# A change to a kernel

A Trainium2 kernel in raw Bass. Each change is traced through the code before it is run; then its result is given, and at the end why.

## The inputs

From the reference program:

~~~python
kernel_name = 'mk_gnn_preln_d1_gnn_r64_d209f4'
_drawn_inputs = setup_inputs
def setup_inputs(seed: int=0):
    np.random.seed(seed)
    _w = jnp.asarray
    def _rec_inputs():
        import jax
        import jax.numpy as jnp
        _gk = jax.random.key(seed)
        x = -0.0001126 + 1 * jax.random.normal(jax.random.fold_in(_gk, 1), (50000, 256), jnp.float32)
        src = jax.random.randint(jax.random.fold_in(_gk, 2), (12500,), 0, 50000, jnp.int32)
        dst = jax.random.randint(jax.random.fold_in(_gk, 3), (12500,), 0, 50000, jnp.int32)
        _o = jnp.argsort(dst, stable=True)
        src = src[_o]
        dst = dst[_o]
        edge_type_8 = jax.random.randint(jax.random.fold_in(_gk, 12), (12500,), 0, 8, jnp.int32)
        return (x, src, dst, edge_type_8)
    x, src, dst, edge_type_8 = _rec_inputs()
    def _L0_gnn_setup():
        import jax, jax.numpy as jnp
        import numpy as np
        N = 30000
        E = 9375
        FIN = 256
        FOUT = 256
        R = 8
        key = jax.random.key(seed)
        ks = jax.random.split(key, 6)
        x = jax.random.normal(ks[0], (N, FIN), dtype=jnp.float32)
        W = jax.random.normal(ks[1], (R, FIN, FOUT), dtype=jnp.float32) * (1.0 / np.sqrt(FIN))
        W_root = jax.random.normal(ks[2], (FIN, FOUT), dtype=jnp.float32) * (1.0 / np.sqrt(FIN))
        bias = jax.random.normal(ks[3], (FOUT,), dtype=jnp.float32) * 0.01
        edge_index = jax.random.randint(ks[4], (2, E), 0, N, dtype=jnp.int64)
        edge_type = jax.random.randint(ks[5], (E,), 0, R, dtype=jnp.int64)
        return {'x': x, 'W': W, 'W_root': W_root, 'bias': bias, 'edge_index': edge_index, 'edge_type': edge_type}
    _L0_gnn_all = _L0_gnn_setup()
    _L0_gnn_in = {k: v for k, v in _L0_gnn_all.items() if k in ('W', 'W_root', 'bias')}
    del _L0_gnn_all
    return {'x': x, 'src': src, 'dst': dst, 'edge_type_8': edge_type_8, 'L0_gnn_W': _L0_gnn_in['W'], 'L0_gnn_W_root': _L0_gnn_in['W_root'], 'L0_gnn_bias': _L0_gnn_in['bias']}
def setup_inputs(seed=0):
    import zlib
    import numpy as np
    out = dict(_drawn_inputs(seed))
    spreads = {}
    factors = {'L0_gnn_bias': 8.0}
    for name, (base, spread) in spreads.items():
        noise = np.random.default_rng([zlib.crc32(name.encode()), seed]).standard_normal(out[name].shape)
        drawn = base * np.exp(spread * noise) if base else spread * noise
        out[name] = jnp.asarray(drawn.astype(out[name].dtype))
    for name, factor in factors.items():
        out[name] = (out[name] * factor).astype(out[name].dtype)
    return out
~~~

## The kernel

This version passes the check below. Parts that the changes do not touch are left out, as marked.

~~~python
import math
from contextlib import ExitStack
import concourse.bass as bass
from concourse import mybir
F32 = mybir.dt.float32
F32R = mybir.dt.float32r
BF16 = mybir.dt.bfloat16
I32 = mybir.dt.int32
ALU = mybir.AluOpType
ACT = mybir.ActivationFunctionType
AX_X = mybir.AxisListType.X
P = 128
DENSE, PAIRS = 4, 2
XRING = 9
MSLOTS, MTILES = 5, 6
ASLOTS, ATILES = 7, 4
PSLOTS = 4
# ... lines 18 to 23 left out
RING = 2 * SORT_BLOCKS
# ... lines 25 to 39 left out
class Job:
    def __init__(self, n, step, pair, dense, number, k, split, b, seeded, copied):
        self.b, self.seeded = b, seeded
        self.copied = not dense and step.kind == MSG and pair in COPIED
        self.n, self.step, self.pair, self.dense, self.split, self.k = n, step, pair, dense, split, k
        self.d = number if dense else None
        self.e = None if dense or self.copied else number - copied
        self.c = copied
        self.agg = not dense and step.kind == AGG
        self.tile = None if dense else step.nth * step.edge_tiles + 2 * pair
class Step:
    def __init__(self, plan, s):
        self.s = s
        self.kind = max(k for k in range(7) if plan.first[k] <= s)
        self.nth = s - plan.first[self.kind]
        self.xslot, self.x_landed = s % XRING, 16 * (s // XRING + 1)
        self.edge_tiles = {MSG: MTILES, AGG: ATILES}.get(self.kind, 0)
        self.tiles = DENSE + self.edge_tiles
        ring = {MSG: MSLOTS, AGG: ASLOTS}.get(self.kind, 1)
        self.slot, self.turn = self.nth % ring, self.nth // ring
        self.gx = MTILES * self.slot
        self.gm = AGG_M[self.slot % ASLOTS]
class Plan:
    def __init__(self, n, f, e, r):
# ... lines 64 to 70 stand in the diff
        assert self.BLOCKS % SORT_BLOCKS == 0
        lengths = [PRE_STEPS, self.BLOCKS // SORT_BLOCKS, LINK_STEPS, self.TILES // MTILES, BRIDGE_STEPS,
                   self.BLOCKS // ATILES]
        lengths.append(self.STEPS - sum(lengths))
        assert min(lengths) > 0
        self.first = [sum(lengths[:k]) for k in range(len(lengths) + 1)]
        self.steps = [Step(self, s) for s in range(self.STEPS)]
        self.jobs, dense, edges, split, seeds, copied = [], 0, 0, 0, 0, 0
        for st in self.steps:
            st.jobs, count = [], [0, 0]
            whole = st.kind in (LINK, BRIDGE) and st.s + 2 >= self.first[st.kind + 1]
            for c in ORDER.get(st.kind, "DD"):
# ... lines 83 to 85 left out
                halves = not is_dense or pair in SPLIT[st.kind] and not whole
                j = Job(len(self.jobs), st, pair, is_dense, dense if is_dense else edges, split, halves,
                        seeds, is_dense and pair in SEEDED[st.kind], copied)
                copied += j.copied
                dense, edges, split = dense + is_dense, edges + (not is_dense), split + halves
                seeds += j.seeded
# ... lines 92 to 97 left out
def build(nc, x, src, dst, etype, W, W_root, bias, out):
    N, F = x.shape
    R = W.shape[0]
    E = src.shape[0]
    KC = F // P
    pl = Plan(N, F, E, R)
    BLOCK, BLOCKS, TILES, STEPS = pl.BLOCK, pl.BLOCKS, pl.TILES, pl.STEPS
    SORT0, LINK0, MSG0, BRIDGE0, AGG0, ROOT0 = (pl.first[k] for k in (SORT, LINK, MSG, BRIDGE, AGG, ROOT))
    COLS = TILES + BLOCKS
# ... lines 107 to 110 left out
    assert F == 2 * P and PAD + 1 < (1 << 16) and TILES <= P and BLOCKS <= P and R == 1 << TYPE_BITS
    ctx = ExitStack()
    with ctx:
        def sb(name, shape, dt=F32):
            return ctx.enter_context(nc.sbuf_tensor(name, shape, dt))
        early = ExitStack()
        taken = [0]
        def pre(name, shape, dt=F32):
            taken[0] += cdiv(math.prod(shape[1:]) * (2 if dt == BF16 else 4), 64) * 64
            return early.enter_context(nc.sbuf_tensor(name, shape, dt))
        def ps(name, shape, dt=F32):
# ... lines 122 to 128 stand in the diff
        wr_b = sb("wr_b", [P, KC, F], F32R)
        ident = sb("ident", [P, P])
        eps = sb("eps", [P, 1])
        warm = sb("warm", [P, 1])
# ... lines 133 to 139 stand in the diff
        midx = sb("midx", [P, BLOCKS], I32)
        oidx = sb("oidx", [P, BLOCKS], I32)
        packs_i = sb("packs_i", [1, MSTEPS], I32)
        need_i = sb("need_i", [1, 2, BLOCKS], I32)
# ... lines 144 to 150 stand in the diff
        nmean = [sb(f"nmean{u}", [P, DENSE + MTILES]) for u in range(4)]
        h = [sb(f"h{v}", [P, 2, F]) for v in range(2)]
        whole = ExitStack()
        hT = [whole.enter_context(nc.sbuf_tensor(f"hT{v}", [P, 2 * KC, P], F32)) for v in range(2)]
        whole.close()
        hT_a = [sb(f"hT_a{v}", [P, 2 * KC, P], F32R) for v in range(2)]
        hT_b = [sb(f"hT_b{v}", [P, 2 * KC, P], F32R) for v in range(2)]
        lanes = pre("lanes", [P, RING, P])
        tiles1 = pre("tiles1", [P, RING, TILES])
        under_sort = taken[0]
        upper = pre("upper", [P, P])
        ones = pre("ones", [P, P])
        iota_i = pre("iota_i", [P, P], I32)
        iota_f = pre("iota_f", [P, P])
        line_i = pre("line_i", [P, 1], I32)
        line_f = pre("line_f", [P, 1])
        types_i = pre("types_i", [P, R], I32)
# ... lines 168 to 174 stand in the diff
        rows = pre("rows", [BLOCKS, P])
        rowt = pre("rowt", [BLOCKS, P])
        rowe = pre("rowe", [BLOCKS, P])
        rowx = pre("rowx", [BLOCKS, P])
        rowo = pre("rowo", [BLOCKS, P])
        rowg = pre("rowg", [BLOCKS, P])
        onehot = pre("onehot", [BLOCKS, FLAT + 1])
        notfirst = pre("notfirst", [BLOCKS, FLAT + 2])
        rank = pre("rank", [BLOCKS, FLAT + 1])
        back = pre("back", [BLOCKS, FLAT + 1])
        total = pre("total", [P, 8, R])
        total_i = pre("total_i", [P, 2, R], I32)
        rowp = pre("rowp", [BLOCKS, P])
        rowp_i = pre("rowp_i", [BLOCKS, 3, P], I32)
# ... lines 189 to 195 left out
        tile_type = pre("tile_type", [1, TILES])
        packs = pre("packs", [1, 2, TILES // 2])
# ... lines 198 to 202 left out
        w_a = pre("w_a", [P, KC * R * F], F32R)
        w_b = pre("w_b", [P, KC * R * F], F32R)
        early.close()
        orow = sb("orow", [P, BLOCKS, F])
        ROW = 4 * F
# ... lines 208 to 212 left out
        psT = [ps(f"psT{v}", [P, 2 * KC, P]) for v in range(2)]
        psO = [ps(f"psO{v}", [P, 2, F]) for v in range(PSLOTS)]
# ... lines 215 to 217 left out
        s_pool = sem("s_pool")
# ... lines 219 to 226 left out
        s_ltype = sem("s_ltype")
        s_lsrc = sem("s_lsrc")
        s_ldst = sem("s_ldst")
# ... lines 230 to 253 left out
        inv_ready = sem("inv_ready")
        nm_ready = sem("nm_ready")
        ln_ready = sem("ln_ready")
        normed = sem("normed")
        turned = sem("turned")
        hT_ready = sem("hT_ready")
        hb_ready = sem("hb_ready")
        wa_ready = sem("wa_ready")
        wb_ready = sem("wb_ready")
        prods = sem("prods")
        joins = sem("joins")
# ... lines 265 to 270 stand in the diff
        s_ready = sem("s_ready")
        carry = sem("carry")
        rows_out = sem("rows_out")
        s_scat = sem("s_scat")
        block = ctx.enter_context(nc.Block())
        def node_rows(t, st):
            r0 = min(st.s * pl.GROUP, LASTROW)
            return t[r0:r0 + pl.GROUP, :].rearrange("(p j) f -> p (j f)", p=P)
        def flat(t):
            return t[:, :, :].rearrange("p a b -> p (a b)")
        def by_type(t):
# ... lines 282 to 284 left out
        def read_out(eng, j):
            if j.dense:
# ... lines 287 to 291 left out
        def edges_done(eng, st):
            wait(eng, fin_c, max([j.c + 1 for j in st.jobs if j.copied], default=0))
            wait(eng, fin_e, max([j.e + 1 for j in st.jobs if not j.dense and not j.copied], default=0))
        def part(c):
            wide = KC * R * F // WPARTS
            return slice(c * wide, (c + 1) * wide)
        def edge_x(st, q):
            if st.kind == MSG:
                return gs[:, st.gx + 2 * q:st.gx + 2 * q + 2, :]
            b = place(st.nth * ATILES + 2 * q)
            return orow[:, b:b + 2, :]
        @block.sync
        def _(sp):
            LAST = pl.FULL - 1
            TAIL = E - (BLOCK * LAST - 1)
            def load_list(row, lst, width, signal):
                body = bass.AP(tensor=lst.tensor, offset=BLOCK - 1, ap=[[BLOCK, LAST - 1], [1, width]])
                sp.dma_start(row[1:LAST, 0:width], body).then_inc(signal, 16)
                sp.dma_start(row[0:1, 1:width], lst[0:width - 1].rearrange("(a c) -> a c", a=1)).then_inc(signal, 16)
                sp.dma_start(row[LAST:LAST + 1, 0:TAIL],
                             lst[E - TAIL:E].rearrange("(a c) -> a c", a=1)).then_inc(signal, 16)
            def load_x(s):
                sp.dma_start(flat(xr[s % XRING]), node_rows(x, pl.step(s))).then_inc(x_in[s % XRING], 16)
            sp.wait_ge(s_fill, 1)
            b1 = bias.rearrange("(a c) -> a c", a=1)
# ... lines 317 to 325 stand in the diff
                sp.dma_start(bias_two[:, t, :], b1.broadcast_to([P, F])).then_inc(s_btwo, 16)
            load_x(5)
            for k in range(KC):
                sp.dma_start(w_sb[:, k * R * F:(k + 1) * R * F].rearrange("p (r o) -> p r o", r=R),
# ... lines 330 to 339 stand in the diff
                if st.s + XRING < STEPS:
                    load_x(st.s + XRING)
            for st in pl.steps:
                sp.wait_ge(fin_d, PAIRS * (st.s + 1))
                if st.s == STEPS - 1:
                    relay(pl.step(st.s - 1))
                sp.dma_start(node_rows(out, st), flat(xr[st.xslot])).then_inc(x_out[st.xslot], 16)
                if st.kind == MSG:
                    edges_done(sp, st)
                    sp.dma_start(msgs[st.nth * MTILES * P:(st.nth + 1) * MTILES * P, :].rearrange("(k p) f -> p k f", k=MTILES),
                                 gs[:, st.gx:st.gx + MTILES, :]).then_inc(m_out[st.slot], 16)
# ... lines 351 to 358 stand in the diff
                    edges_done(sp, st)
                    spread_dst(pl.step(st.s + 2))
                if 0 < st.s < STEPS - 1:
                    relay(pl.step(st.s - 1))
            relay(pl.step(STEPS - 1))
        @block.gpsimd
        def _(pool):
            G = nc.gpsimd
            G.memset(bias3[:, :], 0.0).then_inc(s_fill, 1)
            G.memset(rowt_i[:, :], R).then_inc(s_fill, 1)
            G.memset(rows_i[:, :], 0).then_inc(s_fill, 1)
            G.memset(rowd_i[:, :], PAD).then_inc(s_fill, 1)
# ... lines 371 to 390 stand in the diff
                    wait(pool, s_perm, b + 1 - RING)
                    G.tensor_scalar(lanes[:, b % RING, :], iota_f[:, :], coll[:, b:b + 1], None,
                                    ALU.is_equal).then_inc(s_lane, 1)
            pool.wait_ge(s_tile, BLOCKS // BATCH)
            for c in range(WPARTS):
                pool.wait_ge(s_rounded, c + 1)
                G.tensor_tensor(w_b[:, part(c)], w_sb[:, part(c)], w_a[:, part(c)].bitcast(F32),
                                ALU.subtract).then_inc(s_halved, 1)
            def gather_x(st):
                for k in range(MTILES):
                    c = st.nth * MTILES + k
                    G.indirect_dma_start(
                        out=gs[:, st.gx + k, :], out_offset=None, in_=x[:, :],
                        in_offset=bass.IndirectOffsetOnAxis(ap=gidx[:, c:c + 1], axis=0)).then_inc(g_in[st.slot], 16)
            def gather_block(b):
                G.indirect_dma_start(
                    out=orow[:, place(b), :], out_offset=None, in_=x[:, :],
                    in_offset=bass.IndirectOffsetOnAxis(ap=gidx[:, TILES + b:TILES + b + 1], axis=0)
                ).then_inc(a_in[b // ATILES], 16)
            def gather_m(st):
                for k in range(ATILES):
                    c = st.nth * ATILES + k
                    G.indirect_dma_start(
                        out=gs[:, st.gm + k, :], out_offset=None, in_=msgs[:, :],
# ... lines 415 to 417 left out
            for s in range(MSG0, BRIDGE0):
                st = pl.step(s)
                wait(pool, m_out[st.slot], 16 * st.turn)
                gather_x(st)
                if st.nth == AHEAD0 - 1:
                    pool.wait_ge(s_turned, 3)
                    pool.sem_inc(fetches, 1)
                if st.nth >= AHEAD0:
                    for b in range(AHEAD * (st.nth - AHEAD0), AHEAD * (st.nth + 1 - AHEAD0)):
                        gather_block(b)
# ... lines 428 to 433 stand in the diff
            for t in range(ASLOTS):
                gather_m(pl.step(AGG0 + t))
            pool.wait_ge(s_need, 1)
            pool.wait_ge(s_weights, 1)
            edges_done(pool, pl.step(BRIDGE0 - 1))
            pool.sem_inc(fetches, 1)
            for s in range(AGG0, ROOT0):
                if s >= AGG0 + 1 and s - 1 + ASLOTS < ROOT0:
                    edges_done(pool, pl.step(s - 1))
                    pool.sem_inc(fetches, 1)
                    gather_m(pl.step(s - 1 + ASLOTS))
                for b in range(fetched, min(fetched + ATILES, BLOCKS)):
                    gather_block(b)
                fetched = min(fetched + ATILES, BLOCKS)
            for b in range(pl.FULL):
                if b % ATILES == 0:
                    edges_done(pool, pl.step(AGG0 + b // ATILES))
                steps_needed = G.value_load(need_i[0:1, 1, b:b + 1], min_val=1, max_val=STEPS)
                pool.wait_ge(rows_out, steps_needed)
                pool.sem_inc(fetches, 1)
                G.indirect_dma_start(
# ... lines 455 to 458 left out
        def _(act):
            A = nc.scalar
            A.dma_start(flat(xr[0]), node_rows(x, pl.step(0))).then_inc(x_in[0], 16)
# ... lines 462 to 464 left out
            def deviations(st):
                n, u = st.tiles, st.s % 2
                act.wait_ge(stats, st.s + 1)
                A.activation(std[u][:, 0:n], raw[u][:, 0:n, 2], ACT.Sqrt, scale=1.0 / F,
                             bias=eps[:, 0:1]).then_inc(std_ready, 1)
            def norm(j):
# ... lines 471 to 474 left out
                for c in range(2):
                    t = 2 * j.pair + c
                    rows1 = xr[st.xslot][:, t, :] if j.dense else edge_x(st, j.pair)[:, c, :]
                    t += 0 if j.dense else DENSE
                    ins = A.activation(h[j.n % 2][:, c, :], rows1, ACT.Relu,
                                       scale=rstd[u][:, t:t + 1], bias=nmean[u][:, t:t + 1])
                ins.then_inc(normed, 1)
# ... lines 482 to 486 left out
            def carry_on(j, c):
# ... lines 488 to 490 left out
                to = pl.step(AGG0 + b // ATILES)
                if b % ATILES == 0:
                    act.wait_ge(m_in[to.slot], 16 * ATILES * (to.turn + 1))
                act.wait_ge(joins, b)
                A.activation(gs[0:1, to.gm + b % ATILES, :], psO[j.n % PSLOTS][0:1, c, :], ACT.Copy).then_inc(carry, 1)
            def seed(j):
                if not j or not j.seeded:
# ... lines 498 to 501 left out
                A.activation(psO[j.n % PSLOTS][:, :, :], bias_two[:, :, :], ACT.Copy).then_inc(seeds, 1)
            def take_message(j):
                if j and j.copied:
                    act.wait_ge(prods, j.n + 1)
                    A.activation(edge_x(j.step, j.pair), psO[j.n % PSLOTS][:, :, :], ACT.Copy).then_inc(fin_c, 1)
            def round_weights(c):
                act.wait_ge(s_w, 16 * KC)
# ... lines 509 to 515 left out
            for st in pl.steps:
                after_edges = st.s > 0 and pl.step(st.s - 1).kind in EDGES
                nxt, far = pl.step(st.s + 1), pl.step(st.s + 2)
                if after_edges and st.kind not in EDGES:
                    deviations(nxt)
                for i, j in enumerate(st.jobs):
                    for back_by in (2, 1):
                        old = pl.job(j.n - 1 - back_by)
                        if old and old.agg:
# ... lines 525 to 530 left out
                    if i == 0 and after_edges and st.kind in EDGES:
                        deviations(nxt)
                if far and st.kind not in EDGES:
                    deviations(far)
                if st.kind == SORT and st.nth < WPARTS:
                    round_weights(st.nth)
        @block.vector
        def _(dve):
            V = nc.vector
            chain, pe_done = [0], [0]
            def link(ins):
                chain[0] += 1
                ins.then_inc(s_c, 1)
                dve.wait_ge(s_c, chain[0])
# ... lines 545 to 547 left out
            def to_pe(ins):
                ins.then_inc(s_pv, 1)
            def bn(st, pairs):
                for q in pairs:
                    if q == 0:
                        dve.wait_ge(x_in[st.xslot], st.x_landed)
                    if q == PAIRS:
                        if st.kind == MSG:
                            dve.wait_ge(g_in[st.slot], 16 * MTILES * (st.turn + 1))
                        else:
                            dve.wait_ge(a_in[st.nth], 16 * ATILES)
                    rows2 = xr[st.xslot][:, 2 * q:2 * q + 2, :] if q < PAIRS else edge_x(st, q - PAIRS)
                    ins = V.bn_stats(raw[st.s % 2][:, 2 * q:2 * q + 2, :].rearrange("p t c -> p (t c)"),
                                     rows2.rearrange("p t f -> p f t"))
                    if q == st.tiles // 2 - 1:
                        ins.then_inc(stats, 1)
            def scales(st):
# ... lines 565 to 568 left out
                ins = V.scalar_tensor_tensor(out=nmean[u][:, 0:n], in0=raw[st.s % 2][:, 0:n, 1], scalar=-1.0,
                                             in1=rstd[u][:, 0:n], op0=ALU.mult, op1=ALU.mult)
                if st.kind == AGG:
                    ins.then_inc(nm_ready, 1)
                    dve.wait_ge(nm_ready, st.nth + 1)
                    V.memset(rstd[u][0:1, DENSE:n], 0.0)
                    ins = V.memset(nmean[u][0:1, DENSE:n], 0.0)
                ins.then_inc(ln_ready, 1)
# ... lines 577 to 586 left out
            def take_types():
                dve.wait_ge(s_ltype, 48)
                link(V.tensor_copy(rowt[:, :], rowt_i[:, :]))
                link(V.memset(rowt[:, 0:1], float(R)))
                tb = rowt[:, :].rearrange("b (a j) -> b a j", a=1).broadcast_to([BLOCKS, R, P])
                yb = types[0:BLOCKS, :].rearrange("b (r a) -> b r a", a=1).broadcast_to([BLOCKS, R, P])
                link(V.tensor_tensor(by_type(onehot), tb, yb, ALU.is_equal))
            def rank_types():
                link(V.tensor_tensor_scan(rank[:, 0:FLAT], notfirst[:, 0:FLAT], onehot[:, 0:FLAT], 0.0, ALU.mult, ALU.add))
                to_pe(V.tensor_copy(total[0:BLOCKS, 0, :], by_type(rank)[:, :, P - 1]))
            def type_starts():
                from_pe()
                link(V.tensor_scalar(total[:, 1, :], psP[:, 16:16 + R], float(P - 1), None, ALU.add))
# ... lines 600 to 602 left out
                link(V.tensor_tensor_scan(total[:, 3, :], ones[:, 0:R], total[:, 2, :], 0.0, ALU.mult, ALU.add))
                link(V.tensor_tensor(total[:, 4, :], total[:, 3, :], total[:, 2, :], ALU.subtract))
                link(V.scalar_tensor_tensor(out=total[0:BLOCKS, 5, :], in0=total[0:BLOCKS, 4, :], scalar=float(P),
                                            in1=psP[0:BLOCKS, 0:R], op0=ALU.mult, op1=ALU.add))
                link(V.tensor_scalar(total[0:BLOCKS, 5, :], total[0:BLOCKS, 5, :], -1.0, None, ALU.add))
            def places():
                ob = total[0:BLOCKS, 5, :].rearrange("b (r a) -> b r a", a=1).broadcast_to([BLOCKS, R, P])
                link(V.tensor_tensor(by_type(rank), by_type(rank), ob, ALU.add))
                link(V.tensor_tensor(rank[:, 0:FLAT], rank[:, 0:FLAT], onehot[:, 0:FLAT], ALU.mult))
            def own_places():
                link(V.tensor_reduce(rowp[:, :], by_type(rank).rearrange("b r j -> b j r"), AX_X, ALU.add))
                link(V.tensor_copy(rowp_i[:, 0, :], rowp[:, :]))
                link(V.tensor_scalar(rowp_i[:, 1, :], rowp_i[:, 0, :], P - 1, None, ALU.bitwise_and))
                link(V.tensor_scalar(rowp_i[:, 2, :], rowp_i[:, 0, :], 7, None, ALU.arith_shift_right))
            def take_sources():
                dve.wait_ge(s_lsrc, 48)
                link(V.tensor_copy(rows[:, :], rows_i[:, :]))
                link(V.tensor_scalar(rowpad[:, :], rowt[:, :], float(R), float(BIG), ALU.is_ge, ALU.mult))
            def split_places():
                link(V.tensor_copy(rowpf[:, 0, :], rowp_i[:, 1, :]))
                link(V.tensor_tensor(rowpf[:, 1, :], rowp_i[:, 2, :], rowpad[:, :], ALU.add))
                to_pe(V.memset(rowpf[:, 1, 0:1], float(BIG)))
# ... lines 625 to 630 left out
            def one_hot_tiles(c):
                for b in range(c * BATCH, (c + 1) * BATCH):
                    wait(dve, s_perm, b + 1 - RING)
                    if lanes_on_dve(c):
                        V.tensor_scalar(lanes[:, b % RING, :], iota_f[:, :], coll[:, b:b + 1], None, ALU.is_equal)
                    ins = V.tensor_scalar(tiles1[:, b % RING, :], iota_f[:, 0:TILES], colq[:, b:b + 1], cols_[:, b:b + 1],
                                          ALU.is_equal, ALU.mult)
                ins.then_inc(s_tile, 1)
            def take_sorted():
                dve.wait_ge(s_perm, BLOCKS)
                V.tensor_copy(gidx[:, 0:TILES], psR[:, 0:TILES]).then_inc(s_gidx, 1)
# ... lines 642 to 646 left out
            def pack_types():
                from_pe()
                link(V.tensor_copy(tile_type[:, :], psP[0:1, 0:TILES]))
                two = tile_type[:, :].rearrange("a (q t) -> a t q", t=2)
                link(V.scalar_tensor_tensor(out=packs[:, 0, :], in0=two[:, 1, :], scalar=float(R), in1=two[:, 0, :],
                                            op0=ALU.mult, op1=ALU.add))
                three = packs[:, 0, :].rearrange("a (q t) -> a t q", t=3)
                part = packs[:, 1, 0:MSTEPS]
                link(V.scalar_tensor_tensor(out=part, in0=three[:, 2, :], scalar=float(R * R), in1=three[:, 1, :],
                                            op0=ALU.mult, op1=ALU.add))
                link(V.scalar_tensor_tensor(out=part, in0=part, scalar=float(R * R), in1=three[:, 0, :],
                                            op0=ALU.mult, op1=ALU.add))
# ... lines 659 to 665 stand in the diff
            def destination_rows():
                link(V.tensor_tensor(rowx[:, :], rowd[:, 0:P], rowd[:, 1:P + 1], ALU.is_equal))
# ... lines 668 to 673 stand in the diff
                V.tensor_copy(gidx[:, TILES:COLS], psP[:, 0:BLOCKS]).then_inc(s_turned, 1)
                V.tensor_copy(midx[:, :], psP[:, BLOCKS:2 * BLOCKS]).then_inc(s_turned, 1)
                V.tensor_copy(oidx[:, :], psP[:, 2 * BLOCKS:3 * BLOCKS]).then_inc(s_turned, 1)
                link(V.tensor_copy(cold[:, :], psP[:, 3 * BLOCKS:4 * BLOCKS]))
            def same_rows():
                sb8 = rowx[:, 0:P - 1].rearrange("b (a j) -> b a j", a=1).broadcast_to([BLOCKS, R, P - 1])
                link(V.tensor_copy(by_type(notfirst)[:, :, 1:P], sb8))
                link(V.memset(onehot[:, FLAT:FLAT + 1], 0.0))
                link(V.memset(by_type(notfirst)[:, :, 1:2], 1.0))
            def forward_runs(half):
                c = slice(half * FLAT // 2, (half + 1) * FLAT // 2)
                link(V.tensor_tensor_scan(rank[:, c], notfirst[:, c], onehot[:, c], 0.0, ALU.mult, ALU.add))
# ... lines 686 to 689 left out
            def backward_high():
                link(V.tensor_tensor_scan(back[:, FLAT:FLAT // 2:-1], notfirst[:, FLAT + 1:FLAT // 2 + 1:-1],
                                          onehot[:, FLAT:FLAT // 2:-1], 0.0, ALU.mult, ALU.add))
            def backward_low():
                link(V.tensor_tensor_scan(back[:, FLAT // 2::-1], notfirst[:, FLAT // 2 + 1:0:-1],
                                          onehot[:, FLAT // 2::-1], 0.0, ALU.mult, ALU.add))
            def run_ends():
                link(V.tensor_copy(link_col[:, 0, :], by_type(rank)[:, :, P - 1]))
                link(V.tensor_copy(link_col[:, 1, :], by_type(back)[:, :, 1]))
                link(V.tensor_copy(link_col[:, 2, :], rowx[:, 0:1].broadcast_to([BLOCKS, R])))
                to_pe(V.tensor_tensor(link_col[:, 3, :], rowd[:, 1:2].broadcast_to([BLOCKS, R]),
                                      rowd[:, P - 1:P].broadcast_to([BLOCKS, R]), ALU.is_equal))
# ... lines 702 to 706 left out
            def join_blocks():
# ... lines 708 to 710 left out
                link(V.tensor_tensor(fa[:, 1:B], jn[:, 1:B], wh[:, 0:B - 1], ALU.mult))
                link(V.tensor_tensor(fc[:, 1:B], jn[:, 1:B], tl[:, 0:B - 1], ALU.mult))
                link(V.tensor_tensor(ga[:, 0:B - 1], jn[:, 1:B], wh[:, 1:B], ALU.mult))
                link(V.tensor_tensor(gc[:, 0:B - 1], jn[:, 1:B], hd[:, 1:B], ALU.mult))
            def carry_counts():
                fa, fc, ga, gc, cf, cb = (carry_row[:, c, :] for c in range(6))
                link(V.tensor_tensor_scan(cf, fa, fc, 0.0, ALU.mult, ALU.add))
                to_pe(V.tensor_tensor_scan(cb[:, ::-1], ga[:, ::-1], gc[:, ::-1], 0.0, ALU.mult, ALU.add))
# ... lines 719 to 729 left out
            def own_counts():
                link(V.tensor_tensor(rank[:, 0:FLAT], rank[:, 0:FLAT], onehot[:, 0:FLAT], ALU.mult))
# ... lines 732 to 742 left out
            def take_weights():
                from_pe()
                link(V.tensor_copy(wcol[:, :], psP[:, 0:BLOCKS]))
# ... lines 746 to 750 left out
            def steps_stored():
                link(V.tensor_scalar(need[:, 0, :], need[:, 0, :], float(LASTROW), None, ALU.is_ge))
                link(V.tensor_copy(need[:, 1, :], need_i[:, 1, :]))
                link(V.tensor_tensor(need[:, 1, :], need[:, 1, :], need[:, 0, :], ALU.add))
                link(V.tensor_scalar(need[:, 1, :], need[:, 1, :], 1.0, float(STEPS), ALU.add, ALU.min))
                V.tensor_copy(need_i[:, 1, :], need[:, 1, :]).then_inc(s_need, 1)
            msg_tasks = {(0, 4): take_destinations, (1, 4): destination_rows, (2, 4): destination_columns,
                         (3, 4): same_rows, (4, 3): forward_low, (4, 4): forward_high,
                         (5, 3): backward_high, (5, 4): backward_low, (6, 3): clear_carries, (6, 4): run_ends,
                         (7, 3): take_ends, (7, 4): join_blocks, (8, 4): carry_counts,
                         (9, 3): forward_joined, (9, 4): forward_high, (10, 3): take_carried,
                         (10, 4): backward_high, (11, 3): backward_low, (11, 4): both_ways, (12, 4): own_counts,
# ... lines 763 to 773 stand in the diff
                    dve.wait_ge(hT_ready, j.n + 1)
                    wait(dve, prods, j.n - 1)
                    V.tensor_tensor(hT_b[j.n % 2][:, :, :], psT[j.n % 2][:, :, :], hT_a[j.n % 2][:, :, :].bitcast(F32),
                                    ALU.subtract).then_inc(hb_ready, 1)
            def finish(j):
                st, v = j.step, j.n % PSLOTS
                if j.copied:
                    return
                if j.dense:
                    dve.wait_ge(prods, j.n + 1)
                    rows2 = xr[st.xslot][:, 2 * j.pair:2 * j.pair + 2, :]
                    V.scalar_tensor_tensor(out=rows2, in0=psO[v][:, :, :], scalar=0.0, in1=rows2,
                                           op0=ALU.max, op1=ALU.add).then_inc(fin_d, 1)
                elif st.kind == MSG:
                    dve.wait_ge(prods, j.n + 1)
                    V.tensor_copy(edge_x(st, j.pair), psO[v][:, :, :]).then_inc(fin_e, 1)
                else:
                    if j.tile + 2 < BLOCKS:
                        dve.wait_ge(carry, j.tile + 3)
                    else:
                        dve.wait_ge(joins, BLOCKS)
# ... lines 795 to 807 stand in the diff
                nxt, far = pl.step(st.s + 1), pl.step(st.s + 2)
                after_edges = st.s > 0 and pl.step(st.s - 1).kind in EDGES
                if st.s == AGG0:
                    dve.wait_ge(m_in[st.slot], 16 * ATILES)
                    V.memset(gs[0:1, st.gm, :], 0.0).then_inc(carry, 1)
                if st.kind in EDGES:
                    pieces = iter(all_pairs(far))
                    for i, j in enumerate(st.jobs):
                        last = i == len(st.jobs) - 1
                        split(pl.job(j.n + 1))
                        if i == 1 and after_edges:
                            scales(nxt)
                        if j.dense or st.kind == MSG:
# ... lines 821 to 824 left out
                        if j.dense and st.kind == AGG:
                            finish(pl.job(j.n - 1))
                        if i == 2 and nxt.kind == AGG:
                            select(nxt)
                        if st.kind == MSG and (st.nth, i) in msg_tasks:
                            msg_tasks[st.nth, i]()
# ... lines 831 to 833 left out
                if st.kind == PRE:
                    first_tasks[2 * st.nth]()
                if st.s == LINK0:
                    take_sorted()
                sort = (2 * (st.s + 1 - SORT0), 2 * (st.s + 1 - SORT0) + 1) if nxt and nxt.kind == SORT else ()
                if st.kind == SORT:
# ... lines 840 to 845 left out
                if st.kind == PRE:
                    first_tasks[2 * st.nth + 1]()
# ... lines 848 to 863 left out
                if nxt and nxt.kind == AGG:
                    select(nxt)
        @block.tensor
        def _(pe):
            MM = nc.tensor.matmul
# ... lines 869 to 872 left out
            def count_types():
                from_dve()
                rowtot = total[0:BLOCKS, 0, :]
                MM(psP[0:BLOCKS, 0:R], upper[0:BLOCKS, 0:BLOCKS], rowtot, start=True, stop=True)
                MM(psP[:, 16:16 + R], ones[0:BLOCKS, :], rowtot, start=True, stop=True).then_inc(s_pp, 1)
            def turn_rows(*rows_):
                from_dve()
                for i, row in enumerate(rows_):
                    ins = nc.tensor.transpose(psP[:, i * BLOCKS:(i + 1) * BLOCKS], row, ident[0:BLOCKS, 0:BLOCKS])
                ins.then_inc(s_pp, 1)
            def turn_types():
                from_dve()
                nc.tensor.transpose(psP[0:1, 0:TILES], tile_col[0:TILES, :], ident[0:TILES, 0:TILES]).then_inc(s_pp, 1)
            def turn_ends():
                from_dve()
                for c in range(4):
                    ins = nc.tensor.transpose(psP[0:R, c * BLOCKS:(c + 1) * BLOCKS], link_col[:, c, :],
                                              ident[0:BLOCKS, 0:BLOCKS])
                ins.then_inc(s_pp, 1)
            def turn_carries():
                from_dve()
                for c in range(2):
                    ins = nc.tensor.transpose(psR[0:BLOCKS, c * R:(c + 1) * R], carry_row[:, 4 + c, :], ident[0:R, 0:R])
                ins.then_inc(s_pp, 1)
            def turn_weights():
                from_dve()
                nc.tensor.transpose(psP[:, 0:BLOCKS], roww[:, :], ident[0:BLOCKS, 0:BLOCKS])
                nc.tensor.transpose(psP[0:1, BLOCKS:2 * BLOCKS], rowd[:, P - 1:P],
                                    ident[0:BLOCKS, 0:BLOCKS]).then_inc(s_pp, 1)
            def permute(b):
# ... lines 903 to 906 left out
                MM(psR[:, 0:TILES], lanes[:, b % RING, :], tiles1[:, b % RING, :],
                   start=(b == 0), stop=(b == BLOCKS - 1)).then_inc(s_perm, 1)
            def turn(j):
# ... lines 910 to 914 left out
                for t in range(2):
                    for k in range(KC):
                        ins = nc.tensor.transpose(psT[j.n % 2][:, t * KC + k, :], h[j.n % 2][:, t, k * P:(k + 1) * P],
                                                  ident[:, :])
                ins.then_inc(turned, 1)
            def types_of(st):
# ... lines 921 to 923 left out
                pack = nc.tensor.value_load(packs_i[0:1, st.nth:st.nth + 1], min_val=0, max_val=(1 << TYPE_BITS * MTILES) - 1)
                return [(pack >> (TYPE_BITS * e)) & (R - 1) for e in range(MTILES)]
            def product(j, types_now):
# ... lines 927 to 931 left out
                if j.seeded:
                    pe.wait_ge(seeds, j.b + 1)
                if not j.dense and not j.agg:
                    for i, (left, right) in enumerate(((hT_a, w_a), (hT_a, w_b), (hT_b, w_a))):
                        if i == 2:
                            pe.wait_ge(hb_ready, j.k + 1)
                        for t in range(2):
                            r = types_now[2 * j.pair + t]
                            for k in range(KC):
                                ins = MM(psO[v][:, t, :], left[u][:, t * KC + k, :], right[:, bass.ds(r * F + k * R * F, F)],
                                         start=(i == 0 and t == 0 and k == 0), stop=(i == 2 and t == 1 and k == KC - 1),
# ... lines 943 to 950 stand in the diff
                for i, (left, right) in enumerate(terms):
                    if i == 1 and j.k == 0:
                        pe.wait_ge(wb_ready, 1)
                    if i == 2:
# ... lines 955 to 961 stand in the diff
                if j.agg:
                    join(j, 0)
            def join(j, c):
                st, b = j.step, j.tile + c
                if b % ATILES == 0:
                    pe.wait_ge(s_ready, st.nth + 1)
                    pe.wait_ge(m_in[st.slot], 16 * ATILES * (st.turn + 1))
# ... lines 969 to 975 stand in the diff
            types_now = []
            for st in pl.steps:
                sort = range(st.nth * SORT_BLOCKS, (st.nth + 1) * SORT_BLOCKS) if st.kind == SORT else ()
                if st.kind == MSG:
                    types_now = types_of(st)
                for b in sort[:SORT_BLOCKS // 2]:
                    permute(b)
                for i, j in enumerate(st.jobs):
                    if pl.job(j.n + 1):
                        turn(pl.job(j.n + 1))
                    product(j, types_now)
                    before = pl.job(j.n - 1)
                    if before and before.agg:
# ... lines 989 to 995 left out
                    if i == 2 and st.kind == MSG:
                        if st.nth == 2:
                            turn_rows(rowg[:, :], rowp[:, :], rowo[:, :], rowd[:, 0:P])
                        if st.nth == 7:
                            turn_ends()
                        if st.nth == 9:
                            turn_carries()
                        if st.nth == 15:
# ... lines 1004 to 1007 left out
_INS = ["x", "src", "dst", "edge_type_8", "L0_gnn_W", "L0_gnn_W_root", "L0_gnn_bias"]
def kernel(**inputs):
# ... lines 1010 to 1015 left out
    for name in _INS:
        a = _np.ascontiguousarray(inputs[name])
        arrays[f"in_{name}_dram"] = a
        args.append(nc.dram_tensor(f"in_{name}_dram", a.shape, _mybir.dt.from_np(a.dtype), kind="ExternalInput").ap())
    out = nc.dram_tensor("out_dram", inputs["x"].shape, _mybir.dt.float32, kind="ExternalOutput").ap()
# ... lines 1021 to 1023 left out
~~~

## The check

Each version is built for the chip and then run in the instruction-level simulator with its race detector on. The run must end, and the outputs must be finite and agree with the reference within bounds. A version can fail by a data race, a semaphore race, a deadlock, NaN or inf, wrong values, a read of memory that it has not written, or a refusal by the build. The simulator fills memory that was never written with NaN and refuses most reads of bytes that still belong to an earlier tile.

## Change 1, to the kernel above

~~~diff
--- before.py
+++ after.py
@@ -64,7 +64,7 @@
         self.N, self.F, self.E, self.R = n, f, e, r
         self.GROUP = P * DENSE
         self.STEPS = cdiv(n, self.GROUP)
-        self.BLOCK = P - 1
+        self.BLOCK = P - 2
         self.FULL = cdiv(e, self.BLOCK)
         self.BLOCKS = cdiv(self.FULL, ATILES) * ATILES
         self.TILES = cdiv((e + r * (P - 1)) // P, MTILES) * MTILES
@@ -122,7 +122,7 @@
             return ctx.enter_context(nc.psum_tensor(name, shape, dt))
         def sem(name):
             return ctx.enter_context(nc.semaphore(name))
-        msgs = nc.dram_tensor("msgs", [TILES * P, F], F32, kind="Internal").ap()
+        msgs = nc.dram_tensor("msgs", [TILES * P + 1, F], F32, kind="Internal").ap()
         dsts = nc.dram_tensor("dsts", [BLOCKS, P], F32, kind="Internal").ap()
         wr_sb = sb("wr_sb", [P, KC, F])
         wr_a = sb("wr_a", [P, KC, F], F32R)
@@ -133,7 +133,6 @@
         bias_rows = sb("bias_rows", [P, F], BF16)
         bias_two = sb("bias_two", [P, 2, F])
         ones_all = sb("ones_all", [P, P], BF16)
-        ones_agg = sb("ones_agg", [P, P], BF16)
         cold = sb("cold", [P, BLOCKS])
         wcol = sb("wcol", [P, BLOCKS])
         gidx = sb("gidx", [P, COLS], I32)
@@ -144,7 +143,8 @@
         xr = [sb(f"xr{u}", [P, DENSE, F]) for u in range(XRING)]
         gs = sb("gs", [P, GTILES, F])
         w_sb = gs[:, :, :].rearrange("p a b -> p (a b)")[:, 0:KC * R * F]
-        smat = [sb(f"smat{u}", [P, ATILES, P]) for u in range(2)]
+        smats = sb("smats", [P, 2, ATILES, P])
+        smat = [smats[:, u, :, :] for u in range(2)]
         raw = [sb(f"raw{u}", [P, DENSE + MTILES, 3]) for u in range(2)]
         std = [sb(f"std{u}", [P, DENSE + MTILES]) for u in range(2)]
         rstd = [sb(f"rstd{u}", [P, DENSE + MTILES]) for u in range(4)]
@@ -168,7 +168,7 @@
         types = pre("types", [P, R])
         bias3 = pre("bias3", [P, F])
         bres = pre("bres", [P, F])
-        rowd_i = pre("rowd_i", [BLOCKS, P + 1], I32)
+        rowd_i = pre("rowd_i", [BLOCKS, P], I32)
         rows_i = pre("rows_i", [BLOCKS, P], I32)
         rowt_i = pre("rowt_i", [BLOCKS, P], I32)
         rowd = pre("rowd", [BLOCKS, P + 1])
@@ -265,6 +265,8 @@
         fin_d = sem("fin_d")
         fin_e = sem("fin_e")
         fin_c = sem("fin_c")
+        s_bias_row = sem("s_bias_row")
+        s_bias_lane = sem("s_bias_lane")
         s_dst = sem("s_dst")
         s_dsts = sem("s_dsts")
         d_in = [sem(f"d_in{u}") for u in range(2)]
@@ -317,9 +319,9 @@
             for j in range(3):
                 sp.dma_start(bias3[32 * j:32 * j + 1, :], b1).then_inc(s_bias, 16)
             sp.wait_ge(s_fill, 4)
-            load_list(rowt_i, etype, P, s_ltype)
+            load_list(rowt_i, etype, P - 1, s_ltype)
             load_x(1)
-            load_list(rows_i, src, P, s_lsrc)
+            load_list(rows_i, src, P - 1, s_lsrc)
             for s in range(2, 5):
                 load_x(s)
             for t in range(2):
@@ -330,10 +332,12 @@
                              W[:, k * P:(k + 1) * P, :].rearrange("r p o -> p r o")).then_inc(s_w, 16)
             for s in range(6, XRING):
                 load_x(s)
-            load_list(rowd_i, dst, P + 1, s_ldst)
+            load_list(rowd_i, dst, P, s_ldst)
             def spread_dst(st):
                 rows4 = dsts[st.nth * ATILES:(st.nth + 1) * ATILES, :].rearrange("k e -> (k e)").rearrange("(a c) -> a c", a=1)
-                sp.dma_start(flat(smat[st.nth % 2]), rows4.broadcast_to([P, ATILES * P])).then_inc(d_in[st.nth % 2], 16)
+                for low, high in ((0, 112), (112, P - 1)):
+                    sp.dma_start(smat[st.nth % 2][low:high, :, :].rearrange("p a b -> p (a b)"),
+                                 rows4.broadcast_to([high - low, ATILES * P])).then_inc(d_in[st.nth % 2], 16)
             def relay(st):
                 sp.wait_ge(x_out[st.xslot], st.x_landed)
                 sp.sem_inc(rows_out, 1)
@@ -351,8 +355,10 @@
                 if st.s == MSG0 + 1:
                     sp.wait_ge(s_dst, 1)
                     sp.dma_start(dsts[:, :], rowe[:, :]).then_inc(s_dsts, 16)
+                    sp.dma_start(msgs[TILES * P:TILES * P + 1, :], b1).then_inc(s_bias_row, 16)
                 if st.s == BRIDGE0:
                     sp.wait_ge(s_dsts, 16)
+                    sp.wait_ge(s_bias_lane, 2)
                     for t in range(2):
                         spread_dst(pl.step(AGG0 + t))
                 if st.kind == AGG and st.s + 2 < ROOT0:
@@ -371,20 +377,23 @@
             G.memset(eps[:, :], EPS).then_inc(s_eps, 1)
             G.memset(ident[:, :], 0.0).then_inc(s_pool, 1)
             G.memset(ones_all[:, :], 1.0).then_inc(s_pool, 1)
-            G.memset(ones_agg[:, :], 1.0).then_inc(s_pool, 1)
             G.iota(iota_i[:, :], [[1, P]], base=0, channel_multiplier=0).then_inc(s_pool, 1)
             G.iota(types_i[:, :], [[1, R]], base=0, channel_multiplier=0).then_inc(s_pool, 1)
             G.memset(upper[:, :], 0.0).then_inc(s_pool, 1)
             G.memset(ones[:, :], 1.0).then_inc(s_pool, 1)
             G.memset(notfirst[:, :], 1.0).then_inc(s_pool, 1)
             G.iota(line_i[:, :], [[0, 1]], base=0, channel_multiplier=1).then_inc(s_line, 1)
-            pool.wait_ge(s_pool, 8)
+            pool.wait_ge(s_pool, 7)
             G.affine_select(out=ident[:, :], in_=ident[:, :], compare_op=ALU.not_equal, fill=1.0,
                             base=0, pattern=[[-1, P]], channel_multiplier=1).then_inc(s_pool, 1)
-            G.memset(ones_agg[:, 0:1], 0.0).then_inc(s_pool, 1)
             G.affine_select(out=upper[:, :], in_=upper[:, :], compare_op=ALU.is_ge, fill=1.0,
                             base=0, pattern=[[-1, P]], channel_multiplier=1).then_inc(s_pool, 1)
             G.memset(by_type(notfirst)[:, :, 0:1], 0.0).then_inc(s_pool, 1)
+            pool.wait_ge(s_pool, 10)
+            G.memset(smats[96:P, :, :, :], 1.0).then_inc(s_bias_lane, 1)
+            pool.wait_ge(s_bias_lane, 1)
+            G.memset(smats[96:P, :, :, 0:1], 0.0).then_inc(s_bias_lane, 1)
+            pool.wait_ge(s_bias_lane, 2)
             pool.wait_ge(s_cols, 1)
             for b in range(BLOCKS):
                 if not lanes_on_dve(b // BATCH):
@@ -428,6 +437,7 @@
             for b in range(AHEAD * (MSTEPS - AHEAD0), free_after_sort):
                 gather_block(b)
             fetched = free_after_sort
+            pool.wait_ge(s_bias_row, 16)
             for u in range(MSLOTS):
                 pool.wait_ge(m_out[u], 16 * sum(1 for i in range(MSTEPS) if i % MSLOTS == u))
             pool.sem_inc(fetches, 1)
@@ -659,7 +669,8 @@
                 V.tensor_copy(packs_i[:, :], part).then_inc(s_types, 1)
             def take_destinations():
                 dve.wait_ge(s_ldst, 48)
-                link(V.tensor_copy(rowd[:, :], rowd_i[:, :]))
+                V.tensor_copy(rowd[:, 0:P - 1], rowd_i[:, 0:P - 1])
+                link(V.tensor_copy(rowd[:, P - 1:P + 1], rowd_i[:, P - 2:P]))
                 link(V.tensor_copy(rowe[:, :], rowd[:, 0:P]))
                 link(V.tensor_copy(rowe[:, 0:1], rowd[:, P - 1:P]))
                 dve.sem_inc(s_dst, 1)
@@ -668,6 +679,7 @@
                 link(V.scalar_tensor_tensor(out=rowo[:, :], in0=rowx[:, :], scalar=float(BIG), in1=rowd[:, 0:P],
                                             op0=ALU.mult, op1=ALU.add))
                 link(V.memset(rowo[:, 0:1], float(BIG)))
+                link(V.memset(rowp[:, P - 1:P], float(TILES * P)))
                 to_pe(V.tensor_scalar(rowg[:, :], rowd[:, 0:P], float(N - 1), None, ALU.min))
             def destination_columns():
                 from_pe()
@@ -763,11 +775,12 @@
                          (13, 3): first_counts, (13, 4): last_counts, (14, 4): weights, (15, 4): take_weights,
                          (16, 3): steps_needed, (16, 4): steps_stored}
             def select(st):
-                dve.wait_ge(d_in[st.nth % 2], 16 * (st.nth // 2 + 1))
+                dve.wait_ge(d_in[st.nth % 2], 32 * (st.nth // 2 + 1))
                 for k in range(ATILES):
                     b = st.nth * ATILES + k
-                    ins = V.tensor_scalar(smat[st.nth % 2][:, k, :], smat[st.nth % 2][:, k, :], cold[:, b:b + 1],
-                                          wcol[:, b:b + 1], ALU.is_equal, ALU.mult)
+                    edges = smat[st.nth % 2][0:P - 1, k, :]
+                    ins = V.tensor_scalar(edges, edges, cold[0:P - 1, b:b + 1], wcol[0:P - 1, b:b + 1],
+                                          ALU.is_equal, ALU.mult)
                 ins.then_inc(s_ready, 1)
             def split(j):
                 if j and j.split:
@@ -795,13 +808,13 @@
                     rows2 = edge_x(st, j.pair)
                     V.scalar_tensor_tensor(out=rows2, in0=psO[v][:, :, :], scalar=0.0, in1=rows2,
                                            op0=ALU.max, op1=ALU.add).then_inc(fin_e, 1)
-            dve.wait_ge(s_pool, 5)
+            dve.wait_ge(s_pool, 4)
             link(V.tensor_copy(iota_f[:, :], iota_i[:, :]))
             link(V.tensor_copy(types[:, :], types_i[:, :]))
             bn(pl.step(0), range(PAIRS))
             bias_parts()
             scales(pl.step(0))
-            dve.wait_ge(s_pool, 12)
+            dve.wait_ge(s_pool, 10)
             bn(pl.step(1), range(PAIRS))
             scales(pl.step(1))
             for st in pl.steps:
@@ -943,8 +956,8 @@
                                          skip_group_check=True)
                     ins.then_inc(prods, 1)
                     return
-                if not j.seeded:
-                    MM(psO[v][:, :, :], (ones_agg if j.agg else ones_all)[:, :],
+                if j.dense and not j.seeded:
+                    MM(psO[v][:, :, :], ones_all[:, :],
                        bias_rows[:, :].rearrange("p (a f) -> p a f", a=1).broadcast_to([P, 2, F]),
                        start=True, stop=False, skip_group_check=True)
                 terms = ((hT_a, wr_a), (hT_a, wr_b), (hT_b, wr_a)) if j.split else ((hT, wr_sb),)
@@ -955,7 +968,8 @@
                         pe.wait_ge(hb_ready, j.k + 1)
                     for t in range(2):
                         for k in range(KC):
-                            ins = MM(psO[v][:, t, :], left[u][:, t * KC + k, :], right[:, k, :], start=False,
+                            ins = MM(psO[v][:, t, :], left[u][:, t * KC + k, :], right[:, k, :],
+                                     start=(j.agg and i == 0 and t == 0 and k == 0),
                                      stop=(not j.agg and i == len(terms) - 1 and t == 1 and k == KC - 1),
                                      skip_group_check=True)
                 ins.then_inc(prods, 1)
@@ -969,7 +983,7 @@
                 pe.wait_ge(carry, b + 1)
                 MM(psO[j.n % PSLOTS][:, c, :], smat[st.nth % 2][:, b % ATILES, :], gs[:, st.gm + b % ATILES, :],
                    start=False, stop=True, skip_group_check=True).then_inc(joins, 1)
-            pe.wait_ge(s_pool, 12)
+            pe.wait_ge(s_pool, 10)
             turn(pl.job(0))
             pe.wait_ge(s_wr, 16)
             pe.wait_ge(rows_made, 1)
~~~

### Trace

1. Hunks in order.
- `BLOCK = P - 2`: edges per block, so FULL, the list offsets and the tail.
- `msgs` gains row TILES*P.
- `ones_agg` goes.
- `smats` [P,2,4,128] replaces two smat tensors; `smat[u]` is a view.
- `rowd_i` is P wide.
- New semaphores `s_bias_row`, `s_bias_lane`.
- `load_list` widths drop by one.
- `spread_dst` becomes two DMAs on lanes 0:112 and 112:127.
- A bias DMA into msgs, and a sync wait for `s_bias_lane`.
- Pool memsets and s_pool counts 8, 12, 5 become 7, 10, 4.
- Pool waits for `s_bias_row`.
- `rowd` is built by two copies; `rowp` column 127 is set; `select` uses lanes 0:127 and 32 per turn.
- PE drops the bias matmul for aggregation and sets `start` on the first product.

2. Shapes. E = 12500, BLOCK = 126: FULL = cdiv(12500,126) = 100 and BLOCKS = 100 (before, FULL 99, BLOCKS 100). TILES = 13516//128 = 105, rounded to 108; 18 message steps. The aggregation has 25 steps, so `edges_done(pool, pl.step(AGG0 + b // ATILES))` at b = 96 names step 24, which exists.

3. Lists. LAST = 99, TAIL = 12500 - 12473 = 27. Row b column j holds edge 126b + j - 1. Row 1 starts at offset 125. Row 98 starts at 12347; with width 128 it ends at 12474, inside 12500. Row 0 takes lst[0:127] into columns 1..127. Row 99 takes edges 12473..12499 in columns 0..26. Own edges are columns 1..126, with none lost or doubled: row 98 owns up to 12473 and row 99 column 1 is 12474. With width 127, rowt_i column 127 keeps the memset R and rows_i keeps 0.

4. Does lane 127 disturb sorting? Its type is R, so onehot is 0, and `rank[...P - 1]` still equals the block total, since notfirst is 1 there. `rowpad` gives BIG to a type at or above R, so the lane matches no tile. No.

5. Destinations. `rowd[:, 0:P - 1]` copies columns 0..126; `rowd[:, P - 1:P + 1]` copies rowd_i 126..127. So rowd[127] repeats edge 126 and rowd[128] is the next block's first edge. The first copy carries no increment; is it complete at the link? Both are on VectorE, whose queue the Trainium skill's PSUM page calls strict FIFO, and the second copy's increment is waited for before rowe reads. The two write disjoint columns. Ordered.

6. Stores. `rowx` compares rowd[0:128] with rowd[1:129]: lane 126 always equals lane 127, so lane 126 gets BIG and is never stored; lane 127 is stored when the run ends. Is output row 127 right? rowg gives it the same x row; smat column 127 carries the same destination as 126, so it sums the same edge lanes. The stored row is the right one. In row 99, columns 27..128 are PAD, column 26 differs from 27 and is stored; lane 127 has PAD equal PAD and is BIG.

7. Counts. notfirst at 127 is 1 and onehot 0: forward rank[127] = rank[126]; backward, back[126] = 1*back[127] + onehot[126]. `link_col[:, 3, :]` compares rowd[1] with rowd[127], the last own edge. rowe column 0 takes the same value. The joining lines are partly left out; with this lane continuing the run, the printed scans pass values through it unchanged. `turn_weights` reads rowd[:, P - 1:P], still the block's last destination, which is the largest since dst is sorted.

8. Bias lane. Pool writes ones to smats[96:128], waits for 1, zeroes column 0, waits for 2. Start partition 96 is a quadrant start. The wait between them orders the overlapping bytes. Sync waits `s_bias_lane` 2 before the first spread, which rewrites lanes 96..126 only; lane 127 stays 1 in columns 1..127 of each tile. Later spreads, 0:112 and 112:127, and `select` on 0:P-1 never touch lane 127. PE reaches smat through s_ready, after d_in, after the sync wait; the memsets are ordered before it by that chain.

9. Moving side of lane 127. `V.memset(rowp[:, P - 1:P], float(TILES * P))` = 13824, exact in fp32, is linked; task (1,4) ends in `to_pe`, and `turn_rows` at nth 2 transposes rowp; midx lane 127 is 13824 for all 100 blocks. msgs has 13825 rows, so it is in bounds. Row 13824 is written by the sync DMA at MSG0+1, and pool waits `s_bias_row` 16 before any gather_m. The wait sits after all of pool's message gathers, so the sync step it needs is not held up. Any bounds operand of gather_m is left out.

10. Values. join adds smat[127,m]*bias: bias once for m ≥ 1, none for m = 0. Row 0 is the carry, which must hold no bias; the removed `ones_agg` had column 0 zero likewise. Row 0's dense part is zero, by the memsets of rstd and nmean at lane 0. Operands are fp32, so bias precision is not lowered.

11. PSUM bits. psO[v] is [128,2,256] fp32 = 2048 bytes, one bank. For an agg job the first product has start true at i=0,t=0,k=0 and clears the whole bank's bits; t=0,k=1 adds; t=1,k=0 finds bits clear and overwrites; later terms and the join add. Edge jobs always have `split` true, so three terms. Seeded jobs are dense, and start stays False for them; unseeded dense jobs keep the ones matmul. Does the first product need a wait that stood beside the removed matmul? No wait was removed; those at the product's head are left out and remain.

12. Semaphores. s_pool: ident, ones_all, iota_i, types_i = 4, then upper, ones, notfirst = 7; then ident, upper, notfirst again = 10. Printed waits 4, 7, 10 agree. Uses of s_pool in omitted lines cannot be seen. d_in: 32 per step; nth 0 waits 32, nth 2 waits 64, nth 24 on d_in[0] waits 416 = 13*32. The DMA page warns about a shared semaphore when a later transfer can fill in early; here the next pair on that semaphore is issued only after `edges_done(sp, st)`, past the wait, and the wait needs both halves in full. That also orders the overwrite after the joins, since fin_e follows carry or joins.

13. Legality and space. smat slices keep dim 0 as partitions and merge contiguous (4,128). SBUF shrinks by 256 bytes per lane. lanes and tiles1 come first in the early region, so under_sort is unchanged. How the left-out place() uses the rest cannot be seen.

14. Forecast. No fault was met. The riskiest new access is the gather of msgs row 13824 into lane 127, closed by `pool.wait_ge(s_bias_row, 16)`, with the smat lane closed by `sp.wait_ge(s_bias_lane, 2)`. Residual doubt rests on omitted count and weight lines. A pass is expected.

Verdict before the run: it passes the check (chance of passing: 87 in 100).

### Result

The version passed the check. It also gave the right result on a Trainium2 chip.

## Why change 1 passed

A near version failed with a data race:

~~~text
RaceCondition: Serialization hazard (Pool instruction with Q7 core 6 writing SBUF partitions 96-111 then Pool instruction with Q7 core 0 writing SBUF partitions 96-111): the earlier instruction is Pool instruction #21 and engine Pool is only synchronized with Pool instructions through #17 when the current instruction issues; two Q7 cores both reading, or both writing, the same 16 SBUF partitions at the same time can corrupt data and hang the Pool engine (seen on trn2 hardware). Make the Pool engine wait for the earlier instruction's completion before it issues the current one.
Earlier instruction:
[cut]
~~~

From that version to this one:

~~~diff
--- before.py
+++ after.py
@@ -390,7 +390,9 @@
                             base=0, pattern=[[-1, P]], channel_multiplier=1).then_inc(s_pool, 1)
             G.memset(by_type(notfirst)[:, :, 0:1], 0.0).then_inc(s_pool, 1)
+            pool.wait_ge(s_pool, 10)
             G.memset(smats[96:P, :, :, :], 1.0).then_inc(s_bias_lane, 1)
             pool.wait_ge(s_bias_lane, 1)
             G.memset(smats[96:P, :, :, 0:1], 0.0).then_inc(s_bias_lane, 1)
+            pool.wait_ge(s_bias_lane, 2)
             pool.wait_ge(s_cols, 1)
             for b in range(BLOCKS):
~~~

The easiest place to break was the new pair of Pool memsets on `smats[96:P, ...]`. Their operand starts at partition 96, and the Q7 cores are counted from the start partition, so core 0 serves partitions 96-111. The Pool instructions before them start at partition 0, where core 6 serves 96-111. The buffers differ but the partitions are the same, and Pool program order does not hold one core back for another, as the Trainium skill's GPSIMD page states.

The near version lacked `pool.wait_ge(s_pool, 10)`. Its message names core 6 writing 96-111 under instruction #21, then core 0 writing 96-111, with Pool synchronized only through #17. Core 6 first and core 0 second fits a start-0 instruction followed by the first smats memset. Which initializer #21 is stays unprinted; likely it is one of the three after `pool.wait_ge(s_pool, 7)`. The rule on two cores writing the same partitions comes from the message.

In this version `pool.wait_ge(s_pool, 10)` needs all ten increments, those three included, before the start-96 memset issues. `pool.wait_ge(s_bias_lane, 1)` separates the two memsets. The added `pool.wait_ge(s_bias_lane, 2)` guards the mirror case, the second memset against later start-0 Pool work such as the `lanes` writes (the near version lacked it too, but its message names only the earlier pair; no run with the first wait and without this one is shown).

The trace in hindsight. No step decided the real risk. Step 8 took up the two memsets but asked only about overlapping bytes; it never tested which Q7 core serves partitions 96-111 before and after them. It mentions the wait between them but not why `pool.wait_ge(s_pool, 10)` stands ahead or `pool.wait_ge(s_bias_lane, 2)` after. Step 12 counts the 10 correctly without that reason.

Step 8 is loose in "rewrites lanes 96..126 only", which holds only among the lanes that the memsets had written: the two spread pieces, 0:112 and 112:127, write lanes 0..126. Lane 127 is untouched, as it said.

The result settles the doubts of steps 7, 9, 12 and 13 about left-out count lines, gather bounds, `s_pool` uses and `place()`, for the inputs checked.

To carry over. When a change adds a GpSimd compute instruction whose operand starts at a partition other than 0, check that Pool waits for completion between it and neighbouring Pool instructions that reach the same 16 partitions through another Q7 core, both reading or both writing, even when the buffers differ.
